# Three-stage attention decoder layer with a top-2 mixture-of-experts block

A Trainium2 kernel in raw Bass, and a series of changes to it. Each change is traced through the code, then its result is given.

The kernel runs 24 attention steps, eight 128-row tiles through each of self-attention, cross-attention and a rotary grouped attention, and then routes every row to two of eight experts. The tensor engine does projections, scores and expert matmuls, the scalar engine exponents, gates and PSUM copies, the vector engine softmax, residuals and routing, and gpsimd key expansion, row scales and indirect gathers. Routed rows are gathered from DRAM into `xg` in pairs, pass through an expert loop with a run-time trip count `last`, are kept in `eo`, stored to `y_d` by the sync engine and gathered back into `yg`. Each engine has its own instruction stream, and counted semaphores such as `g_gather`, `pe_h`, `d_hh`, `d_eo` and `y_out_s` order the reuse of banks and buffers between streams.

## The inputs

The reference program's inputs, by name, type and shape:

~~~text
x: float32 [16, 64, 128]
ctx_1024: float32 [16, 64, 128]
L0_attn_W1: float32 [128, 384]
L0_attn_b1: float32 [384]
L0_attn_W2: float32 [128, 128]
L0_attn_b2: float32 [128]
L0_xattn_wq: float32 [128, 128]
L0_xattn_bq: float32 [128]
L0_xattn_wk: float32 [128, 128]
L0_xattn_bk: float32 [128]
L0_xattn_wv: float32 [128, 128]
L0_xattn_bv: float32 [128]
L0_xattn_wo: float32 [128, 128]
L0_xattn_bo: float32 [128]
L0_ffn_norm1_w: float32 [128]
L0_ffn_Wq: float32 [128, 128]
L0_ffn_Wk: float32 [128, 32]
L0_ffn_Wv: float32 [128, 32]
L0_ffn_Wo: float32 [128, 128]
L0_ffn_norm2_w: float32 [128]
L0_ffn_router_w: float32 [128, 8]
L0_ffn_router_b: float32 [8]
L0_ffn_W1: float32 [8, 128, 512]
L0_ffn_b1: float32 [8, 512]
L0_ffn_W2: float32 [8, 128, 512]
L0_ffn_b2: float32 [8, 512]
L0_ffn_W3: float32 [8, 512, 128]
L0_ffn_b3: float32 [8, 128]
~~~

## The kernel

This version passes the check below. Parts that the changes do not touch are left out, as marked.

~~~python
from contextlib import ExitStack
import numpy as np
import concourse.bass as bass
from concourse import mybir
F32 = mybir.dt.float32
BF16 = mybir.dt.bfloat16
I32 = mybir.dt.int32
ALU = mybir.AluOpType
ACT = mybir.ActivationFunctionType
AX = mybir.AxisListType
P = 128
D = 128
S = 64
B = 16
NT = B * S // P
HD = 8
NP = 8
FF = 512
NE = 8
SCALE = float(HD) ** -0.5
STAGES = 3
STEPS = STAGES * NT
RT_EXP = 12
LN_EPS = 1e-5
RMS_EPS = 1e-6
NG = 26
NJ = 24
C_ID = 0
C_I2 = C_ID + P
C_MASK = C_I2 + S
C_COS = C_MASK + 512
C_SIN = C_COS + D
C_MA = C_SIN + D
C_M8 = C_MA + 2
C_IOTA = C_M8 + NP
C_TRI = C_IOTA + P
C_J = C_TRI + P
C_K = C_J + NG
C_LT = C_K + NE
C_P = C_LT + NE * NE
C_T = C_P + 1
C_ORD = C_T + 2 * NT
C_END = C_ORD + NE
def decoder_kernel(nc, t_in, consts, out):
    ctx = ExitStack()
    with ctx:
        def sb(name, shape, dt=F32):
            return ctx.enter_context(nc.sbuf_tensor(name, shape, dt))
        def sem(name):
            return ctx.enter_context(nc.semaphore(name))
        bank = [ctx.enter_context(nc.psum_tensor(f"bank{i}", [P, 512], F32)) for i in range(8)]
# ... lines 52 to 54 left out
        ps_v = ps_xt[:, 2 * P:3 * P]
        cst = sb("cst", [P, C_END])
        ident = cst[:, C_ID:C_ID + P]
        fold2 = cst[:, C_I2:C_I2 + S]
        mask_a = cst[:, C_MA:C_MA + 2]
        mask_p = cst[:, C_M8:C_M8 + NP]
        ident_bf = sb("ident_bf", [P, P], BF16)
        mask_bf = sb("mask_bf", [P, 512], BF16)
# ... lines 63 to 71 left out
        wx_raw = sb("wx_raw", [P, 4, D])
        wkv_raw = sb("wkv_raw", [P, 2, 32])
        w_q = sb("w_q", [P, 3, D])
        w_k = sb("w_k", [P, 3, D])
        w_v = sb("w_v", [P, 3, D])
        w_o = sb("w_o", [P, 3, D])
        bias_col = sb("bias_col", [P, 3, 3])
        bias_qa = sb("bias_qa", [P, 3, 2])
        bias_row = sb("bias_row", [P, 2, D])
        w_norm = sb("w_norm", [P, 2, D])
        rope_c = sb("rope_c", [P, D])
        rope_s = sb("rope_s", [P, D])
        xt = sb("xt", [P, 2, 2, P])
        q2 = sb("q2", [P, 3, 2, 2, S])
        kt = sb("kt", [P, 2, P])
        k2 = sb("k2", [P, 3, 2, NP, S])
        vbd = sb("vbd", [P, 4, 2, 4, 2, 17])
        s_sb = sb("s_sb", [P, 2, 512])
        p_sb = sb("p_sb", [P, 2, 512])
        pt_sb = sb("pt_sb", [P, 2, 512])
        smax = sb("smax", [P, 2, NP])
        rsum = sb("rsum", [P, 2, 2 * NP])
        o_sb = sb("o_sb", [P, 2, 2, NP, 2, HD])
        ot_sb = sb("ot_sb", [P, 2, P])
        res = sb("res", [P, 2, D])
        stats = sb("stats", [P, 2, 6])
        mv = sb("mv", [P, 2, 2])
        rstd = sb("rstd", [P, 2, 4])
        half_neg = sb("half_neg", [P, 1])
        all_in = sb("all_in", [P, 1])
        rope_a = sb("rope_a", [P, D])
        rope_b = sb("rope_b", [P, D])
        sq = sb("sq", [P, D])
        w1 = sb("w1", [P, NE, FF])
        w2 = sb("w2", [P, NE, FF])
        w3 = sb("w3", [P, NE, 4, D])
        rw = sb("rw", [P, NE])
        rb = sb("rb", [P, NE])
        b_raw = sb("b_raw", [NE, 2 * FF + D])
        b_hi = sb("b_hi", [NE, 2 * FF + D], BF16)
        b_mid = sb("b_mid", [NE, 2 * FF + D], BF16)
        b_lo = sb("b_lo", [NE, 2 * FF + D], BF16)
        b_row = sb("b_row", [3, NE, 2 * FF + D], BF16)
        xm = sb("xm", [P, NT, D])
        xmt = sb("xmt", [P, NT, D])
        logit = sb("logit", [P, NT, NE])
        rt = sb("rt", [P, 8, NT, NE])
        rv = sb("rv", [P, 8, NT])
        sel = sb("sel", [P, NT, NE], BF16)
        tri_bf = sb("tri_bf", [P, P], BF16)
        iota_bf = sb("iota_bf", [P, P], BF16)
        all1_bf = sb("all1_bf", [P, P], BF16)
        over = sb("over", [P, NE, NE])
        n_tiles = sb("n_tiles", [P, NE])
# ... lines 126 to 167 left out
        c_bqa = sem("c_bqa")
        c_rope = sem("c_rope")
        c_resb = sem("c_resb")
        c_bparts = sem("c_bparts")
        c_half = sem("c_half")
        c_hot = sem("c_hot")
# ... lines 174 to 199 left out
        d_xr = sem("d_xr")
        d_xm = sem("d_xm")
        g_k2 = sem("g_k2")
        g_rs = sem("g_rs")
        g_rq = sem("g_rq")
        d_fmv = sem("d_fmv")
        g_frs = sem("g_frs")
        d_ord = sem("d_ord")
        pe_rt_turn = sem("pe_rt_turn")
        a_rt_copy = sem("a_rt_copy")
        pe_lg = sem("pe_lg")
        d_lg = sem("d_lg")
        d_rt = sem("d_rt")
        a_rt = sem("a_rt")
        pe_rank = sem("pe_rank")
        pe_tok = sem("pe_tok")
        d_sel = sem("d_sel")
        d_ex = sem("d_ex")
        d_xs = sem("d_xs")
        d_hot = sem("d_hot")
        d_tok = sem("d_tok")
        xm_out = sem("xm_out")
        y_zero = sem("y_zero")
        y_out_s = sem("y_out_s")
        g_all = sem("g_all")
        g_gather = sem("g_gather")
        g_yg = [sem(f"g_yg{t}") for t in range(NT)]
        pe_xgt = sem("pe_xgt")
        a_xgt = sem("a_xgt")
        pe_h = sem("pe_h")
        a_silu = sem("a_silu")
        d_hh = sem("d_hh")
        pe_ht = sem("pe_ht")
        a_ht = sem("a_ht")
        pe_e = sem("pe_e")
        d_eo = sem("d_eo")
        d_acc = sem("d_acc")
        d_fin = sem("d_fin")
        xm_d = nc.dram_tensor("xm_scratch", (NT * P, D), F32, kind="Internal").ap()
        y_d = nc.dram_tensor("y_scratch", (NJ * P, D), F32, kind="Internal").ap()
        block = ctx.enter_context(nc.Block())
        def rstd_sum(n):
            return mv[:, n % 2, 0:1]
        def cnt_rs(n):
            return n + 1 if n < NT else (NT + 2 * (n - NT + 1) if n < 2 * NT else 3 * NT + (n - 2 * NT + 1))
        @block.sync
        def _(sp):
            tiles = "(t c) s e -> (c s) t e"
            sp.dma_start(x_tok[:, :, :], t_in["x"].rearrange(tiles, c=2)).then_inc(in_x, 16)
            sp.dma_start(w_raw[:, :], t_in["L0_attn_W1"]).then_inc(in_w, 16)
            sp.dma_start(w_o[:, 0, :], t_in["L0_attn_W2"]).then_inc(in_w, 16)
            b1 = t_in["L0_attn_b1"].rearrange("(h c d) -> c h d", c=3, d=HD)
            for c in range(3):
                sp.dma_start(bias_col[:, 0, c:c + 1], b1[c].rearrange("h (d u) -> h d u", u=1)).then_inc(in_b, 16)
            for c, n in enumerate(("bq", "bk", "bv")):
                sp.dma_start(bias_col[:, 1, c:c + 1],
                             t_in["L0_xattn_" + n].rearrange("(d u) -> d u", u=1)).then_inc(in_b, 16)
# ... lines 257 to 263 left out
            sp.dma_start(rb[:, :], t_in["L0_ffn_router_b"].rearrange("(a e) -> a e", a=1)
                         .to_broadcast([P, NE])).then_inc(in_moe, 16)
            sp.wait_ge(c_bparts, 5)
            for k, part in enumerate((b_hi, b_mid, b_lo)):
                sp.dma_start(b_row[k:k + 1, :, :], part[:, :]).then_inc(in_brow, 16)
            sp.wait_ge(c_zero, 7)
            sp.dma_start(y_d.rearrange("(a q) e -> q a e", q=P), eo[:, :, :]).then_inc(y_zero, 16)
# ... lines 271 to 273 left out
            sp.wait_ge(y_zero, 16)
            sp.wait_ge(d_ex, 1)
            last = sp.value_load(last_i[0:1, 0:1], min_val=NT - 1, max_val=NJ // 2 - 1)
            with sp.Fori(0, last + 1) as i:
# ... lines 278 to 281 left out
                sp.wait_ge(d_fin, t + 1)
                sp.dma_start(out.rearrange(tiles, c=2)[:, t, :], y_out[:, t, :]).then_inc(out_done, 16)
            sp.wait_ge(out_done, 16 * NT)
        MOE_LOADS = 16 * (2 + NE + 2)
        @block.gpsimd
        def _(pool):
            g = nc.gpsimd
            g.memset(half_neg[:, :], -0.5).then_inc(c_half, 1)
            pool.wait_ge(in_cst, 16)
            pool.wait_ge(in_w, 32)
            wv = w_raw[:, :].rearrange("e (h c d) -> e c h d", c=3, d=HD)
            for c, w in enumerate((w_q, w_k, w_v)):
                g.tensor_copy(w[:, 0, :].rearrange("e (h d) -> e h d", d=HD), wv[:, c]).then_inc(c_wq, 1)
            pool.wait_ge(in_b, 96)
            pool.wait_ge(c_zero, 6)
            for s in range(3):
                for a in range(2):
                    g.tensor_tensor(bias_qa[:, s, a:a + 1], bias_col[:, s, 0:1], mask_a[:, a:a + 1],
                                    ALU.mult).then_inc(c_bqa, 1)
            def first_residual():
                pool.wait_ge(in_x, 16)
                pool.wait_ge(in_w3rd, 16 * 11)
                g.tensor_tensor(res_b[:, 0, :, :], x_tok[:, :, :],
                                bias_row[:, 0:1, :].to_broadcast([P, NT, D]), ALU.add).then_inc(c_resb, 1)
            def late_setup():
                g.tensor_tensor(rope_c[:, :], cst[:, C_COS:C_COS + D], w_norm[:, 0, :], ALU.mult).then_inc(c_rope, 1)
                g.tensor_tensor(rope_s[:, :], cst[:, C_SIN:C_SIN + D], w_norm[:, 0, :], ALU.mult).then_inc(c_rope, 1)
                for i, w in enumerate((w_k, w_v)):
                    g.tensor_copy(w[:, 2, :].rearrange("e (g r d) -> e g r d", r=4, d=HD),
                                  wkv_raw[:, i, :].rearrange("e (g u d) -> e g u d", u=1, d=HD)
                                  .to_broadcast([P, 4, 4, HD])).then_inc(c_wq, 1)
                g.tensor_copy(b_hi[:, :], b_raw[:, :]).then_inc(c_bparts, 1)
                pool.wait_ge(c_bparts, 1)
                g.tensor_tensor(b_raw[:, :], b_raw[:, :], b_hi[:, :], ALU.subtract).then_inc(c_bparts, 1)
                pool.wait_ge(c_bparts, 2)
                g.tensor_copy(b_mid[:, :], b_raw[:, :]).then_inc(c_bparts, 1)
                pool.wait_ge(c_bparts, 3)
                g.tensor_tensor(b_raw[:, :], b_raw[:, :], b_mid[:, :], ALU.subtract).then_inc(c_bparts, 1)
                pool.wait_ge(c_bparts, 4)
                g.tensor_copy(b_lo[:, :], b_raw[:, :]).then_inc(c_bparts, 1)
            def expand_keys(n):
                pool.wait_ge(a_k, n + 1)
                if n >= 3:
                    pool.wait_ge(pe_s, 2 * (n - 2))
                g.tensor_tensor(
                    k2[:, n % 3, :, :, :],
                    kt[:, n % 2, :].rearrange("c (b u k) -> c b u k", b=2, u=1).to_broadcast([P, 2, NP, S]),
                    mask_p.rearrange("c (v p u) -> c v p u", v=1, u=1).to_broadcast([P, 2, NP, S]),
                    ALU.mult).then_inc(g_k2, 1)
            links = [0]
            def link():
                links[0] += 1
                pool.wait_ge(g_rq, links[0])
            def row_scale(n):
                s, i = n // NT, n % 2
                r = rstd[:, i, :]
                if s < 2:
                    pool.wait_ge(d_mv, n + 1)
                    if n >= 2:
                        pool.wait_ge(d_x, n - 1)
                        if n - 2 >= NT:
                            pool.wait_ge(d_ra, 2 * (n - 2 - NT + 1))
                    g.tensor_scalar(r[:, 0:1], mv[:, i, 1:2], LN_EPS, None, ALU.add).then_inc(g_rq, 1)
                    link()
                    g.tensor_tensor(r[:, 1:2], r[:, 0:1], half_neg[:, :], ALU.pow).then_inc(g_rs, 1)
                    if s == 1:
                        pool.wait_ge(g_rs, cnt_rs(n) - 1)
                        g.tensor_tensor(r[:, 2:3], r[:, 1:2], r[:, 1:2], ALU.mult).then_inc(g_rq, 1)
                        link()
                        g.tensor_tensor(r[:, 2:3], r[:, 2:3], mv[:, i, 1:2], ALU.mult).then_inc(g_rq, 1)
                        link()
                        g.tensor_scalar(r[:, 2:3], r[:, 2:3], RMS_EPS, None, ALU.add).then_inc(g_rq, 1)
                        link()
                        g.tensor_tensor(r[:, 3:4], r[:, 2:3], half_neg[:, :], ALU.pow).then_inc(g_rs, 1)
                else:
                    pool.wait_ge(a_sq, n - 2 * NT + 1)
                    pool.wait_ge(d_ra, 2 * NT)
                    if n - 2 >= 2 * NT:
                        pool.wait_ge(d_xm, n - 2 - 2 * NT + 1)
                    g.tensor_scalar(r[:, 0:1], rstd_sum(n), 1.0 / D, RMS_EPS, ALU.mult, ALU.add).then_inc(g_rq, 1)
                    link()
                    g.tensor_tensor(r[:, 1:2], r[:, 0:1], half_neg[:, :], ALU.pow).then_inc(g_rs, 1)
            def add_bias(n):
                if n < NT:
                    pool.wait_ge(d_x, n + 1)
                    g.tensor_tensor(res_b[:, 1, n, :], x1[:, n, :], bias_row[:, 1, :], ALU.add).then_inc(c_resb, 1)
            def last_scale(t):
                pool.wait_ge(d_fmv, t + 1)
                g.tensor_scalar(frstd[:, t, 0:1], fmv[:, t, 1:2], LN_EPS, None, ALU.add).then_inc(g_frs, 1)
                pool.wait_ge(g_frs, 2 * t + 1)
                g.tensor_tensor(frstd[:, t, 1:2], frstd[:, t, 0:1], half_neg[:, :], ALU.pow).then_inc(g_frs, 1)
            expand_keys(0)
            expand_keys(1)
            first_residual()
            for it in range(STEPS + 3):
                if it >= 3:
                    row_scale(it - 3)
                if it + 2 < STEPS:
                    expand_keys(it + 2)
                if it >= 4:
                    add_bias(it - 4)
                if it == 3:
                    late_setup()
            for t in range(NT):
                pool.wait_ge(d_res, 2 * NT + t + 1)
                g.tensor_tensor(base[:, t, :], h3[:, t, :], x2[:, t, :], ALU.add).then_inc(c_base, 1)
            pool.wait_ge(xm_out, 16 * NT)
            pool.wait_ge(d_tok, 1)
            for j in range(NG):
                pool.indirect_dma_start(xg[:, j, :], None, xm_d[:, :],
                                        bass.IndirectOffsetOnAxis(ap=tok_i[:, j:j + 1], axis=0)).then_inc(g_gather, 16)
                if j % 2 == 1:
                    pool.wait_ge(g_gather, 16 * (j + 1))
            last = pool.value_load(last_i[0:1, 0:1], min_val=NT - 1, max_val=NJ // 2 - 1)
            pool.wait_ge(y_out_s, last * 16 + 16)
            g.tensor_tensor(all_in[:, :], half_neg[:, :], half_neg[:, :], ALU.mult).then_inc(g_all, 1)
            pool.wait_ge(g_all, 1)
            for t in range(NT):
                for k in range(2):
                    pool.indirect_dma_start(yg[:, 2 * t + k, :], None, y_d[:, :],
                                            bass.IndirectOffsetOnAxis(ap=slot_i[:, k, t:t + 1], axis=0)).then_inc(g_yg[t], 16)
                if t >= 2:
                    last_scale(t - 2)
            last_scale(NT - 2)
            last_scale(NT - 1)
        @block.tensor
        def _(pe):
            mm = nc.tensor.matmul
            def turn(o, i, idn):
                return mm(o, i, idn, start=True, stop=True, is_transpose=True)
            def turn_x(n):
                s, t = n // NT, n % NT
                if s == 0:
                    pe.wait_ge(in_x, 16)
                elif s == 1:
                    pe.wait_ge(d_x, t + 1)
                    pe.wait_ge(in_ctx, 16)
                else:
                    pe.wait_ge(d_xr, 2 * (t + 1))
                if n >= 1:
                    pe.wait_ge(a_xt, n)
# ... lines 423 to 428 left out
            def project(n):
# ... lines 430 to 439 left out
                if n == 2 * NT:
                    pe.wait_ge(c_wq, 5)
                kv = xt[:, i, 1 if s == 1 else 0, :]
                mm(ps_qkv[:, 0:P], w_q[:, s, :], xt[:, i, 0, :], start=True, stop=True)
                mm(ps_qkv[:, P:2 * P], w_k[:, s, :], kv, start=True, stop=True)
                mm(ps_v, kv, w_v[:, s, :], start=True, stop=True).then_inc(pe_qkv, 1)
            def scores(n, b):
                m, i = 2 * n + b, n % 3
                if b == 0:
                    pe.wait_ge(a_q, 2 * (n + 1))
                    pe.wait_ge(g_k2, n + 1)
                if m >= 2:
                    pe.wait_ge(d_s, m - 1)
                mm(ps_score[b][:, :], ident_bf[:, :], mask_bf[:, :], start=True, stop=False)
                mm(ps_score[b][:, :], q2[:, i, b, :, :].rearrange("c a q -> c (a q)"),
                   k2[:, i, b, :, :].rearrange("c p k -> c (p k)"), start=False, stop=True).then_inc(pe_s, 1)
            def turn_p(n, b):
                m = 2 * n + b
                pe.wait_ge(a_p, m + 1)
                if m >= 2:
                    pe.wait_ge(a_pt, m - 1)
                for j in range(4):
                    k = turn(ps_pt[b][:, j * P:(j + 1) * P], p_sb[:, b, j * P:(j + 1) * P], ident)
                k.then_inc(pe_pt, 1)
            def values(n, b):
                m, i = 2 * n + b, n % 4
                pe.wait_ge(a_pt, m + 1)
                if b == 0:
                    pe.wait_ge(d_v, 4 * (n + 1))
                    if n >= 1:
                        pe.wait_ge(d_o, 2 * n)
                for j in range(4):
                    c = b * 136 + j * 34
                    k = mm(ps_o[:, c:c + 34], pt_sb[:, b, j * P:(j + 1) * P],
                           vbd[:, i, b, j, :, :].rearrange("k p c -> k (p c)"), start=True, stop=True)
                k.then_inc(pe_o, 1)
            def turn_o(n):
                i = n % 2
                pe.wait_ge(d_o, 2 * (n + 1))
                if n >= 1:
                    pe.wait_ge(d_res, n)
                for b in range(2):
                    k = mm(ps_y[:, b * S:(b + 1) * S], o_sb[:, i, b, :, :, :].rearrange("q p a d -> q (p a d)"),
                           fold2, start=True, stop=True)
                k.then_inc(pe_ot, 1)
            def out_proj(n):
                s, i = n // NT, n % 2
                pe.wait_ge(a_ot, n + 1)
                mm(ps_y[:, P:2 * P], ot_sb[:, i, :], w_o[:, s, :], start=True, stop=True).then_inc(pe_y, 1)
            def route_turn(h):
                for t in range(4 * h, 4 * h + 4):
                    pe.wait_ge(d_xm, t + 1)
                    k = turn(ps_pt[h][:, (t % 4) * P:(t % 4 + 1) * P], xm[:, t, :], ident)
                k.then_inc(pe_rt_turn, 1)
            def route_logits(h):
                pe.wait_ge(a_rt_copy, h + 1)
                pe.wait_ge(in_moe, MOE_LOADS)
                for t in range(4 * h, 4 * h + 4):
                    k = mm(ps_qkv[:, t * NE:(t + 1) * NE], xmt[:, t, :], rw[:, :], start=True, stop=True)
                k.then_inc(pe_lg, 1)
# ... lines 500 to 552 left out
            def turn_slots():
                for u in range(2):
                    k = turn(ps_xgt[:, u * P:(u + 1) * P], xs[:, u, :], ident)
                k.then_inc(pe_xgt, 1)
            def expert(j):
                return pe.value_load(ex_i[0:1, bass.ds(j, 1)], min_val=0, max_val=NE - 1)
            def up(u, e):
                for dst, w, c in ((ps_h1, w1, 0), (ps_h2, w2, FF)):
                    mm(dst[u][:, :], xgt[:, u, :], w[:, bass.ds(e, 1), :].rearrange("d a f -> d (a f)"),
                       start=True, stop=False)
                    k = mm(dst[u][:, :], ones_bf[:, :],
                           b_row[:, bass.ds(e, 1), c:c + FF].rearrange("d a f -> d (a f)"), start=False, stop=True)
                k.then_inc(pe_h, 1)
            def turn_h(u):
                for c in range(4):
                    k = turn(ps_ht[:, c * P:(c + 1) * P], hh[:, u, c * P:(c + 1) * P], ident)
                k.then_inc(pe_ht, 1)
            def down(u, e):
                dst = ps_e[u][:, 0:D]
                for c in range(4):
                    mm(dst, ht[:, u, c * P:(c + 1) * P], w3[:, bass.ds(e, 1), c, :].rearrange("d a f -> d (a f)"),
                       start=(c == 0), stop=False)
                mm(dst, ones_bf[:, :], b_row[:, bass.ds(e, 1), 2 * FF:2 * FF + D].rearrange("d a f -> d (a f)"),
                   start=False, stop=True).then_inc(pe_e, 1)
            pe.wait_ge(in_brow, 48)
            pe.wait_ge(in_moe, MOE_LOADS)
            pe.wait_ge(d_ex, 1)
            pe.wait_ge(d_tok, 1)
            ea, eb = expert(0), expert(1)
# ... lines 582 to 619 left out
        def _(act):
            A = nc.scalar.activation
            act.dma_start(cst[:, :], consts).then_inc(in_cst, 16)
            for c, n in enumerate(("wq", "wk", "wv", "wo")):
                act.dma_start(wx_raw[:, c, :], t_in["L0_xattn_" + n]).then_inc(in_wx, 16)
# ... lines 625 to 628 left out
            act.dma_start(w_o[:, 2, :], t_in["L0_ffn_Wo"]).then_inc(in_w3rd, 16)
            act.dma_start(wkv_raw[:, 0, :], t_in["L0_ffn_Wk"]).then_inc(in_w3rd, 16)
            act.dma_start(wkv_raw[:, 1, :], t_in["L0_ffn_Wv"]).then_inc(in_w3rd, 16)
            act.dma_start(b_raw[:, 0:FF], t_in["L0_ffn_b1"]).then_inc(in_w3rd, 16)
            act.dma_start(b_raw[:, FF:2 * FF], t_in["L0_ffn_b2"]).then_inc(in_w3rd, 16)
            act.dma_start(b_raw[:, 2 * FF:], t_in["L0_ffn_b3"]).then_inc(in_w3rd, 16)
            def copy_xt(n):
                act.wait_ge(pe_xt, n + 1)
                if n >= 2:
                    act.wait_ge(pe_qkv, n - 1)
                w = 2 if n // NT == 1 else 1
                A(xt[:, n % 2, 0:w, :].rearrange("c x t -> c (x t)"), ps_xt[:, 0:w * P], ACT.Copy).then_inc(a_xt, 1)
# ... lines 641 to 653 left out
            def exponent(n, b):
                m = 2 * n + b
                act.wait_ge(d_s, m + 1)
                if m >= 2:
                    act.wait_ge(pe_pt, m - 1)
                A(p_sb[:, b, :], s_sb[:, b, :], ACT.Exp, scale=SCALE).then_inc(a_p, 1)
            def copy_pt(n, b):
                m = 2 * n + b
                act.wait_ge(pe_pt, m + 1)
                if m >= 2:
                    act.wait_ge(pe_o, m - 1)
                A(pt_sb[:, b, :], ps_pt[b][:, :], ACT.Copy).then_inc(a_pt, 1)
            def copy_ot(n):
                s = n // NT
                act.wait_ge(pe_ot, n + 1)
                if n >= 2:
                    act.wait_ge(pe_y, n - 1)
                A(ot_sb[:, n % 2, :], ps_y[:, 0:P], ACT.Identity, bias=bias_col[:, s, 2:3]).then_inc(a_ot, 1)
            def square(n):
                t = n - 2 * NT
                act.wait_ge(d_res, n + 1)
                if t >= 1:
                    act.wait_ge(a_sq, t)
                if t >= 2:
                    act.wait_ge(g_rs, cnt_rs(n - 2))
                A(sq[:, :], h3[:, t, :], ACT.Square, accum_out=mv[:, n % 2, 0:1]).then_inc(a_sq, 1)
# ... lines 680 to 710 left out
            def copy_slots():
                A(xgt[:, :, :].rearrange("c u q -> c (u q)"), bank[7][:, 0:2 * P], ACT.Copy).then_inc(a_xgt, 1)
            def gate(u):
                A(silu[:, u, :], ps_h1[u][:, :], ACT.Silu).then_inc(a_silu, 1)
            def copy_ht(u):
                A(ht[:, u, :], bank[4][:, :], ACT.Copy).then_inc(a_ht, 1)
            act.wait_ge(pe_xgt, 1)
            copy_slots()
            for u in range(2):
                act.wait_ge(pe_h, u + 1)
                gate(u)
            act.wait_ge(pe_ht, 1)
            copy_ht(0)
            act.wait_ge(pe_xgt, 2)
            copy_slots()
            act.wait_ge(d_ex, 1)
            last = act.value_load(last_i[0:1, 0:1], min_val=NT - 1, max_val=NJ // 2 - 1)
            with act.Fori(0, last) as i:
                act.wait_ge(pe_h, 2 * i + 3)
                act.wait_ge(d_hh, 2 * i + 1)
                gate(0)
                act.wait_ge(pe_ht, 2 * i + 2)
                act.wait_ge(d_eo, 2 * i + 1)
                copy_ht(1)
                act.wait_ge(pe_h, 2 * i + 4)
                act.wait_ge(d_hh, 2 * i + 2)
                gate(1)
# ... lines 738 to 744 left out
        def _(dve):
            v = nc.vector
            def row_max(n, b):
                m = 2 * n + b
                dve.wait_ge(pe_s, m + 1)
                if m >= 2:
                    dve.wait_ge(d_s, m - 1)
                v.tensor_reduce(smax[:, b, :], ps_score[b][:, :].rearrange("q (p k) -> q p k", k=S),
                                AX.X, ALU.max).then_inc(d_mx, 1)
            def minus_max(n, b):
                m = 2 * n + b
                dve.wait_ge(d_mx, m + 1)
                if m >= 2:
                    dve.wait_ge(a_p, m - 1)
                v.tensor_tensor(s_sb[:, b, :].rearrange("q (p k) -> q p k", k=S),
                                ps_score[b][:, :].rearrange("q (p k) -> q p k", k=S),
                                smax[:, b, :].rearrange("q (p u) -> q p u", u=1).to_broadcast([P, NP, S]),
                                ALU.subtract).then_inc(d_s, 1)
            def copy_v(n):
                i = n % 4
                dve.wait_ge(pe_qkv, n + 1)
                if n == 0:
                    dve.wait_ge(c_zero, 6)
                if n >= 4:
                    dve.wait_ge(pe_o, 2 * (n - 3))
                for b in range(2):
                    for p2 in range(2):
                        v.tensor_copy(vbd[p2 * S:(p2 + 1) * S, i, b, :, p2, 0:16],
                                      ps_v[b * S:(b + 1) * S, :]
                                      .rearrange("k (j p c) -> k j p c", p=2, c=16)[:, :, p2, :]).then_inc(d_v, 1)
            def norm_o(n):
# ... lines 776 to 785 left out
                for a in range(2):
                    q = slice(a * S, (a + 1) * S)
                    v.tensor_tensor(o_sb[q, i, :, :, a, :], o[q, :, :, a * HD:(a + 1) * HD],
                                    rsum[q, i, :].rearrange("q (b p u) -> q b p u", b=2, u=1)
                                    .to_broadcast([S, 2, NP, HD]), ALU.mult).then_inc(d_o, 1)
            def add_res(n):
                s, t, i = n // NT, n % NT, n % 2
                dve.wait_ge(pe_y, n + 1)
                if s < 2:
                    dve.wait_ge(c_resb, 1 if s == 0 else t + 2)
                    if n >= 2:
                        dve.wait_ge(d_x, n - 1)
# ... lines 798 to 807 left out
            def finish(n):
                s, t, i = n // NT, n % NT, n % 2
                dve.wait_ge(g_rs, cnt_rs(n))
                if s < 2:
                    v.tensor_scalar((x1, x2)[s][:, t, :], res[:, i, :], mv[:, i, 0:1], rstd[:, i, 1:2],
                                    ALU.subtract, ALU.mult).then_inc(d_x, 1)
                if s == 1:
                    dve.wait_ge(d_x, n + 1)
                    if t == 0:
                        dve.wait_ge(c_rope, 2)
                    if t >= 1:
                        dve.wait_ge(d_xr, 2 * t)
                    for r, w in ((rope_a, rope_c), (rope_b, rope_s)):
                        v.scalar_tensor_tensor(r[:, :], x2[:, t, :], rstd[:, i, 3:4], w[:, :],
                                               ALU.mult, ALU.mult).then_inc(d_ra, 1)
                    dve.wait_ge(d_ra, 2 * (t + 1))
                    ra = rope_a[:, :].rearrange("q (h e) -> q h e", e=2)
                    rbb = rope_b[:, :].rearrange("q (h e) -> q h e", e=2)
                    half = D // 2
                    v.tensor_tensor(xr[:, t, 0:half], ra[:, :, 0], rbb[:, :, 1], ALU.subtract).then_inc(d_xr, 1)
                    v.tensor_tensor(xr[:, t, half:D], rbb[:, :, 0], ra[:, :, 1], ALU.add).then_inc(d_xr, 1)
                if s == 2:
                    v.scalar_tensor_tensor(xm[:, t, :], h3[:, t, :], rstd[:, i, 1:2], w_norm[:, 1, :],
                                           ALU.mult, ALU.mult).then_inc(d_xm, 1)
            v.memset(vbd[:, :, :, :, :, :], 0.0).then_inc(c_zero, 1)
            v.memset(o_sb[:, :, :, :, :, :], 0.0).then_inc(c_zero, 1)
# ... lines 834 to 841 left out
            v.tensor_copy(ident_bf[:, :], ident).then_inc(c_bf, 1)
            v.tensor_copy(mask_bf[:, :], cst[:, C_MASK:C_MASK + 512]).then_inc(c_bf, 1)
            v.tensor_copy(tri_bf[:, :], cst[:, C_TRI:C_TRI + P]).then_inc(c_hot, 1)
            v.tensor_copy(iota_bf[:, :], cst[:, C_IOTA:C_IOTA + P]).then_inc(c_hot, 1)
            copy_v(0)
            copy_v(1)
# ... lines 848 to 862 left out
            def link(ins):
                chain[0] += 1
                ins.then_inc(d_rt, 1)
                dve.wait_ge(d_rt, chain[0])
# ... lines 867 to 869 left out
            def bc(ap):
                return ap.rearrange("q (t u) -> q t u", u=1).to_broadcast(full)
# ... lines 872 to 876 left out
            def pick(src, vmax, one_hot):
                link(v.tensor_reduce(vmax, src, AX.X, ALU.max))
                link(v.tensor_tensor(rt[:, 0, :, :], src, bc(vmax), ALU.is_equal))
                link(v.tensor_tensor(rt[:, 1, :, :], rt[:, 0, :, :], order, ALU.mult))
                link(v.tensor_reduce(rv[:, 7, :], rt[:, 1, :, :], AX.X, ALU.max))
                link(v.tensor_tensor(one_hot, rt[:, 1, :, :], bc(rv[:, 7, :]), ALU.is_equal))
            pick(lg, rv[:, 0, :], rt[:, 2, :, :])
            link(v.scalar_tensor_tensor(rt[:, 3, :, :], rt[:, 2, :, :], -3.0e38, lg, ALU.mult, ALU.add))
            pick(rt[:, 3, :, :], rv[:, 1, :], rt[:, 4, :, :])
            link(v.tensor_tensor(rv[:, 2, :], rv[:, 1, :], rv[:, 0, :], ALU.subtract))
            assert chain[0] == RT_EXP, chain
            v.tensor_tensor(sel[:, :, :], rt[:, 2, :, :], rt[:, 4, :, :], ALU.add).then_inc(d_sel, 1)
            dve.wait_ge(a_rt, 1)
            link(v.tensor_scalar(rv[:, 4, :], rv[:, 3, :], 1.0, None, ALU.add))
            link(v.reciprocal(rv[:, 5, :], rv[:, 4, :]))
            link(v.tensor_tensor(rv[:, 6, :], rv[:, 3, :], rv[:, 5, :], ALU.mult))
            dve.wait_ge(pe_rank, 1)
            sq8 = [P, NE, NE]
            def rows(c, n):
                return cst[:, c:c + n].rearrange("q (u e) -> q u e", u=1)
            link(v.tensor_tensor(over[:, :, :],
                                 bank[6][:, NT * NE:NT * NE + NE].rearrange("q (e u) -> q e u", u=1).to_broadcast(sq8),
                                 rows(C_K, NE).to_broadcast(sq8), ALU.is_gt))
            link(v.tensor_reduce(n_tiles[:, :], over[:, :, :], AX.X, ALU.add))
            link(v.tensor_tensor(over[:, :, :], rows(C_LT, NE * NE).rearrange("q u (e f) -> q (u e) f", f=NE),
                                 n_tiles[:, :].rearrange("q (u e) -> q u e", u=1).to_broadcast(sq8), ALU.mult))
            link(v.tensor_reduce(first[:, :], over[:, :, :], AX.X, ALU.add))
            link(v.scalar_tensor_tensor(dest[:, :, :], first[:, :].rearrange("q (u e) -> q u e", u=1).to_broadcast(full),
                                        float(P), bank[6][:, 0:NT * NE].rearrange("q (t e) -> q t e", e=NE),
                                        ALU.mult, ALU.add))
            for k in range(2):
                link(v.tensor_tensor(rt[:, k, :, :], rt[:, 2 + 2 * k, :, :], dest[:, :, :], ALU.mult))
                link(v.tensor_reduce(slot_f[:, k, :], rt[:, k, :, :], AX.X, ALU.add))
            sf = slot_f[:, :, :].rearrange("q k t -> q (k t)")
# ... lines 911 to 916 left out
            link(v.tensor_tensor(hi_hot[:, :, :], rows(C_J, NG).to_broadcast(hot),
                                 part_f[:, 1, :].rearrange("q (c u) -> q c u", u=1).to_broadcast(hot), ALU.is_equal))
            v.tensor_scalar(hi_p[:, :, :], hi_hot[:, :, :], cst[:, C_P:C_P + 1], None, ALU.mult).then_inc(d_hot, 1)
            v.tensor_tensor(hi_t[:, :, :], hi_hot[:, :, :],
                            cst[:, C_T:C_T + 2 * NT].rearrange("q (c u) -> q c u", u=1).to_broadcast(hot),
                            ALU.mult).then_inc(d_hot, 1)
            dve.wait_ge(c_hot, 3)
            for c in range(2 * NT):
                v.tensor_scalar(lo_hot[:, c, :], iota_bf[:, :], part_f[:, 0, c:c + 1], None,
                                ALU.is_equal).then_inc(d_hot, 1)
            ex = [1, NJ, NE]
            link(v.tensor_tensor(ex_f[:, :, :], first[0:1, :].rearrange("q (u e) -> q u e", u=1).to_broadcast(ex),
                                 cst[0:1, C_J:C_J + NJ].rearrange("q (j u) -> q j u", u=1).to_broadcast(ex), ALU.is_le))
            link(v.tensor_reduce(ex_n[:, :], ex_f[:, :, :], AX.X, ALU.add))
            link(v.tensor_scalar(ex_i[:, :], ex_n[:, :], -1.0, None, ALU.add))
            link(v.scalar_tensor_tensor(last_i[:, 1:2], first[0:1, NE - 1:NE], -1.0, n_tiles[0:1, NE - 1:NE],
                                        ALU.add, ALU.add))
            v.tensor_scalar(last_i[:, 0:1], last_i[:, 1:2], 1, None, ALU.logical_shift_right).then_inc(d_ex, 1)
            dve.wait_ge(pe_tok, 1)
            v.tensor_copy(tok_i[:, :], bank[7][:, 0:NG]).then_inc(d_tok, 1)
            ps_h2, ps_e = [bank[1], bank[3]], [bank[5], bank[6]]
            def take_slots(j):
                v.tensor_scalar(xs[:, :, :], xg[:, bass.ds(j, 2), :], 0.0, None, ALU.add).then_inc(d_xs, 1)
            def hidden(u):
                v.tensor_tensor(hh[:, u, :], ps_h2[u][:, :], silu[:, u, :], ALU.mult).then_inc(d_hh, 1)
            def keep_out(u, j):
                v.tensor_scalar(eo[:, bass.ds(j, 1), :].rearrange("q a e -> q (a e)"), ps_e[u][:, 0:D],
                                0.0, None, ALU.add).then_inc(d_eo, 1)
            dve.wait_ge(g_gather, 32)
            take_slots(0)
            for u in range(2):
                dve.wait_ge(a_silu, u + 1)
                hidden(u)
            dve.wait_ge(g_gather, 64)
            dve.wait_ge(pe_xgt, 1)
            take_slots(2)
            dve.wait_ge(pe_e, 1)
            dve.wait_ge(y_zero, 16)
            keep_out(0, 0)
            dve.wait_ge(d_ex, 1)
            last = dve.value_load(last_i[0:1, 0:1], min_val=NT - 1, max_val=NJ // 2 - 1)
            with dve.Fori(0, last) as i:
                dve.wait_ge(a_silu, 2 * i + 3)
                dve.wait_ge(pe_ht, 2 * i + 1)
                hidden(0)
                dve.wait_ge(a_silu, 2 * i + 4)
                dve.wait_ge(pe_ht, 2 * i + 2)
                hidden(1)
                dve.wait_ge(g_gather, 32 * i + 96)
                dve.wait_ge(pe_xgt, i + 2)
                take_slots(2 * i + 4)
                dve.wait_ge(pe_e, 2 * i + 2)
                keep_out(1, 2 * i + 1)
                dve.wait_ge(pe_e, 2 * i + 3)
                keep_out(0, 2 * i + 2)
            dve.wait_ge(pe_e, 2 * last + 2)
            keep_out(1, 2 * last + 1)
            fin = [2 * NT]
            def step(ins):
                fin[0] += 1
                ins.then_inc(d_st, 1)
                dve.wait_ge(d_st, fin[0])
            def normalise(t):
                dve.wait_ge(g_frs, 2 * (t + 1))
                v.tensor_scalar(y_out[:, t, :], acc[:, t, :], fmv[:, t, 0:1], frstd[:, t, 1:2],
                                ALU.subtract, ALU.mult).then_inc(d_fin, 1)
            dve.wait_ge(c_base, NT)
            for t in range(NT):
                dve.wait_ge(g_yg[t], 32)
                step(v.scalar_tensor_tensor(acc[:, t, :], yg[:, 2 * t, :], rv[:, 5, t:t + 1], base[:, t, :],
                                            ALU.mult, ALU.add))
                step(v.scalar_tensor_tensor(acc[:, t, :], yg[:, 2 * t + 1, :], rv[:, 6, t:t + 1], acc[:, t, :],
                                            ALU.mult, ALU.add))
                step(v.bn_stats(fstats[:, t, :], acc[:, t, :]))
                v.bn_aggr(fmv[:, t, :], fstats[:, t, :]).then_inc(d_fmv, 1)
# ... lines 992 to 994 left out
def _consts():
# ... lines 996 to 1003 left out
    ang = (r % S).astype(np.float32)[:, None] * theta[None, :].astype(np.float32)
    c[:, C_COS:C_COS + P] = np.repeat(np.cos(ang), 2, axis=1)
    c[:, C_SIN:C_SIN + P] = np.repeat(np.sin(ang), 2, axis=1)
    c[r, C_MA + (r // HD) % 2] = 1
    c[r, C_M8 + r // (2 * HD)] = 1
    c[:, C_IOTA:C_IOTA + P] = r
    c[:, C_TRI:C_TRI + P] = r[:, None] < r[None, :]
# ... lines 1011 to 1018 left out
def kernel(**inputs):
# ... lines 1020 to 1023 left out
    for name, a in inputs.items():
        a = np.ascontiguousarray(a)
        arrays["in_" + name] = a
        t_in[name] = nc.dram_tensor("in_" + name, a.shape, mybir.dt.from_np(a.dtype), kind="ExternalInput").ap()
    arrays["in_consts"] = _consts()
    consts = nc.dram_tensor("in_consts", (P, C_END), F32, kind="ExternalInput").ap()
    out = nc.dram_tensor("out", (B, S, D), F32, kind="ExternalOutput").ap()
# ... lines 1031 to 1034 left out
~~~

## The check

Each version is built for the chip and then run in the instruction-level simulator with its race detector on. The run must end, and the outputs must be finite and agree with the reference within bounds. A version can fail by a data race (a PSUM bank conflict among them), a semaphore race, a deadlock, NaN or inf, wrong values, a read of memory that it has not written, or a refusal by the build. The simulator fills memory that was never written with NaN and refuses most reads of bytes that still belong to an earlier tile.

## Change 1, to the kernel above

~~~diff
--- before.py
+++ after.py
@@ -944,15 +944,14 @@
                                 0.0, None, ALU.add).then_inc(d_eo, 1)
             dve.wait_ge(g_gather, 32)
             take_slots(0)
-            for u in range(2):
-                dve.wait_ge(a_silu, u + 1)
-                hidden(u)
             dve.wait_ge(g_gather, 64)
             dve.wait_ge(pe_xgt, 1)
             take_slots(2)
-            dve.wait_ge(pe_e, 1)
+            for u in range(2):
+                dve.wait_ge(a_silu, u + 1)
+                dve.wait_ge(pe_h, 2 * u + 2)
+                hidden(u)
             dve.wait_ge(y_zero, 16)
-            keep_out(0, 0)
             dve.wait_ge(d_ex, 1)
             last = dve.value_load(last_i[0:1, 0:1], min_val=NT - 1, max_val=NJ // 2 - 1)
             with dve.Fori(0, last) as i:
~~~

The change moves the two `hidden` calls before the vector engine's loop behind `take_slots(2)`, adds a wait on `pe_h` to each, and drops `keep_out(0, 0)` with its wait on `pe_e`. Two things are to be checked: whether `pe_h` can reach `2 * u + 2` before `hidden(u)` has run, and whether `d_eo` and slot 0 of `eo` still get what their waiters and readers need.

`up` adds 1 to `pe_h` per call. The scalar engine waits for `pe_h, u + 1` before its loop and for `2 * i + 3` and `2 * i + 4` inside it, so counts 3 and 4 belong to the second pair of blocks. For u = 0 the new wait asks for 2, which the first pair supplies, and `hidden(0)` brings `d_hh` to 1.

For u = 1 it asks for 4. That is the second pair's `up` with u = 1, which overwrites `ps_h2[1]`, `bank[3]`, where `hidden(1)` has yet to read the first pair's product. This `up`, like the `turn_h` that reads the second half of `hh`, needs `d_hh` at 2, and the second increment is `hidden(1)` itself. The vector engine waits for `pe_h` 4 while the tensor engine, no further than 3, waits for `d_hh` 2.

A second fault lies in `d_eo`. The scalar loop needs 1 before `copy_ht(1)`, and the vector loop needs the later `gate(1)` before its first `keep_out`; slot 0 gets no expert output. `hidden(1)` stands before that loop, so its circle closes first.

Verdict: it deadlocks.

Result: the version deadlocked.

~~~text
DeadlockException: Deadlock detected!
simulate(): machine quiescent with 7 timeline(s) still parked — deadlock:
  Core 0: DVE waits for PE, PE waits for DVE.
  The program has branches, so an instruction said to be still to come may never run.
  Core 0: DVE is stuck at I-3993 (TensorTensor, kernel.py:941): pe_h (Sem183) is 3 and must be >= 4. PE I-2156 (Matmult, kernel.py:563) adds 1 on each pass of its loop, and PE is stuck in that loop at I-2158; 1 more instruction would add to it.
  Core 0: PE is stuck at I-2158 (EventSemaphore, just before kernel.py:411): d_hh (Sem185) is 1 and must be >= 2. DVE I-3993 (TensorTensor, kernel.py:941) would add 1, but DVE is stuck at it; 2 more instructions would add to it.
[cut]
~~~

## Change 2, to the kernel above

~~~diff
--- before.py
+++ after.py
@@ -394,8 +394,6 @@
                     pool.wait_ge(g_gather, 16 * (j + 1))
             last = pool.value_load(last_i[0:1, 0:1], min_val=NT - 1, max_val=NJ // 2 - 1)
             pool.wait_ge(y_out_s, last * 16 + 16)
-            g.tensor_tensor(all_in[:, :], half_neg[:, :], half_neg[:, :], ALU.mult).then_inc(g_all, 1)
-            pool.wait_ge(g_all, 1)
             for t in range(NT):
                 for k in range(2):
                     pool.indirect_dma_start(yg[:, 2 * t + k, :], None, y_d[:, :],
~~~

The change removes the small multiply into `all_in` and the wait on `g_all` that stood between the wait on `y_out_s` and the gathers into `yg`. Two things are to be checked: whether the wait for `last * 16 + 16` on `y_out_s` by itself orders every gather behind all stores to `y_d`, and whether no other instruction relies on `all_in` or `g_all`.

The sync engine waits for `y_zero` and then enters `with sp.Fori(0, last + 1) as i:`. The gpsimd wait asks for `last * 16 + 16`, which is 16 for each of `last + 1` trips, or 192 at the largest `last` of 11. A DMA counts 16 when all of it has landed, so this total leaves no store's share to be covered by another's. The Trainium skill's DMA page says that a semaphore wait happens on the issuing sequencer before dispatch. The indirect gathers follow that wait in the gpsimd stream, so each is issued with every store landed. The removed multiply read `half_neg` twice and touched neither `y_d` nor `yg`.

`g_all` took its increment from that multiply and was consumed by `pool.wait_ge(g_all, 1)` on the same engine; both lines go together. `all_in` was the multiply's output. The gathers' operands are `yg`, `y_d` and `slot_i`, and their completions go to `g_yg[t]`, where the vector engine still waits for 32, two gathers of 16. No wait loses its increment.

Verdict: it passes the check.

Result: the version passed the check.

## Change 3, on top of change 2

~~~diff
--- before.py
+++ after.py
@@ -98,7 +98,6 @@
         mv = sb("mv", [P, 2, 2])
         rstd = sb("rstd", [P, 2, 4])
         half_neg = sb("half_neg", [P, 1])
-        all_in = sb("all_in", [P, 1])
         rope_a = sb("rope_a", [P, D])
         rope_b = sb("rope_b", [P, D])
         sq = sb("sq", [P, D])
@@ -960,7 +959,7 @@
                 dve.wait_ge(a_silu, 2 * i + 4)
                 dve.wait_ge(pe_ht, 2 * i + 2)
                 hidden(1)
-                dve.wait_ge(g_gather, 32 * i + 96)
+                dve.wait_ge(g_gather, 32 * i + 66)
                 dve.wait_ge(pe_xgt, i + 2)
                 take_slots(2 * i + 4)
                 dve.wait_ge(pe_e, 2 * i + 2)
~~~

The change deletes the buffer `all_in` and lowers the loop's wait on `g_gather` before `take_slots(2 * i + 4)` from `32 * i + 96` to `32 * i + 66`. Two things are to be checked: whether no remaining instruction names `all_in`, and whether a count of `32 * i + 66` means that slots `2 * i + 4` and `2 * i + 5` of `xg` have landed in full.

In the version it starts from, the wait on `y_out_s` is followed directly by gathers whose operands are `yg`, `y_d` and `slot_i`. The multiply that wrote `all_in` is already absent there, so the deleted declaration of 4 bytes per partition takes no operand away. The first place holds.

Each gather into `xg` adds 16 to `g_gather`, and `take_slots(2 * i + 4)` reads two slots through `bass.ds(j, 2)`. At i = 0 those are slots 4 and 5, complete when gathers 0 to 5 have given 96. The wait now asks for 66. Gpsimd's `pool.wait_ge(g_gather, 16 * (j + 1))` runs only for odd j: it passes at 64, and gathers 4 and 5 are then issued with no wait between them.

The Trainium skill's DMA page says that all 16 engines of a software-generated DMA post their own +1, and that only the full count means landed data. Two such posts, from gather 4 or from gather 5, lift 64 to 66. The wait names neither gather's completion, and `pe_xgt` at 2 concerns earlier slots. `take_slots(4)` can read `xg` while both gathers are still writing it.

Verdict: it fails with a semaphore race.

Result: the version failed with a semaphore race.

~~~text
SemaphoreRace: DVE (I-4030) waits for semaphore $172 g_gather >= 66, which can be met by Pool (I-494) (incremented it to 80) and also by Pool (I-494) (incremented it to 80), Pool (I-497) (incremented it to 96), Pool (I-501) (incremented it to 112), Pool (I-504) (incremented it to 128), Pool (I-508) (incremented it to 144), Pool (I-511) (incremented it to 160), Pool (I-515) (incremented it to 176), Pool (I-518) (incremented it to 192), Pool (I-522) (incremented it to 208), Pool (I-525) (incremented it to 224), Pool (I-529) (incremented it to 240), Pool (I-532) (incremented it to 256), Pool (I-539) (incremented it to 288): on hardware the wait may pass after either.
~~~

## Change 4, on top of change 2

This one passes the check and is taken as given; a later change starts from it.

~~~diff
--- before.py
+++ after.py
@@ -98,7 +98,6 @@
         mv = sb("mv", [P, 2, 2])
         rstd = sb("rstd", [P, 2, 4])
         half_neg = sb("half_neg", [P, 1])
-        all_in = sb("all_in", [P, 1])
         rope_a = sb("rope_a", [P, D])
         rope_b = sb("rope_b", [P, D])
         sq = sb("sq", [P, D])
@@ -221,7 +220,6 @@
         xm_out = sem("xm_out")
         y_zero = sem("y_zero")
         y_out_s = sem("y_out_s")
-        g_all = sem("g_all")
         g_gather = sem("g_gather")
         g_yg = [sem(f"g_yg{t}") for t in range(NT)]
         pe_xgt = sem("pe_xgt")
~~~

## Change 5, on top of change 4

~~~diff
--- before.py
+++ after.py
@@ -958,7 +958,7 @@
                 dve.wait_ge(a_silu, 2 * i + 4)
                 dve.wait_ge(pe_ht, 2 * i + 2)
                 hidden(1)
-                dve.wait_ge(g_gather, 32 * i + 96)
+                dve.wait_ge(g_gather, 32 * i + 66)
                 dve.wait_ge(pe_xgt, i + 2)
                 take_slots(2 * i + 4)
                 dve.wait_ge(pe_e, 2 * i + 2)
~~~

The change lowers the count of `g_gather` for which the vector engine's loop waits before `take_slots(2 * i + 4)` from `32 * i + 96` to `32 * i + 66`. Two things are to be checked: whether that count implies that both gathers into the `xg` slots being read have completed, and whether the gpsimd wait after every second gather keeps later gathers' increments out of that count.

Gather j writes slot j of `xg` and adds 16 to `g_gather`. `take_slots(2 * i + 4)` reads slots `2 * i + 4` and `2 * i + 5`, so both have landed only when `2 * i + 6` gathers have counted, a total of `32 * i + 96`. At i = 0 the new wait asks for 66, which is 30 short: 64 from gathers 0 to 3, plus 2. The Trainium skill's DMA page has each of 16 engines post +1 for its own share, so 2 posts say nothing about the remaining 30.

The gpsimd wait stands under `if j % 2 == 1:`. After gather 3 it holds until 64, then gathers 4 and 5 are issued back to back, and the next hold, for 96, comes after gather 5. That keeps gather 6 from being issued early, but it does not separate 4 from 5.

Posts from either can cross 66, so the wait may pass on gather 4, on gather 5 or on one post from each. `take_slots(4)` then reads `xg` slots that the gathers are still filling.

Verdict: it fails with a semaphore race.

Result: the version failed with a semaphore race.

~~~text
SemaphoreRace: DVE (I-4030) waits for semaphore $171 g_gather >= 66, which can be met by Pool (I-494) (incremented it to 80) and also by Pool (I-494) (incremented it to 80), Pool (I-497) (incremented it to 96), Pool (I-501) (incremented it to 112), Pool (I-504) (incremented it to 128), Pool (I-508) (incremented it to 144), Pool (I-511) (incremented it to 160), Pool (I-515) (incremented it to 176), Pool (I-518) (incremented it to 192), Pool (I-522) (incremented it to 208), Pool (I-525) (incremented it to 224), Pool (I-529) (incremented it to 240), Pool (I-532) (incremented it to 256), Pool (I-539) (incremented it to 288): on hardware the wait may pass after either.
~~~

## Change 6, to the kernel above

~~~diff
--- before.py
+++ after.py
@@ -303,22 +303,22 @@
                 pool.wait_ge(in_w3rd, 16 * 11)
                 g.tensor_tensor(res_b[:, 0, :, :], x_tok[:, :, :],
                                 bias_row[:, 0:1, :].to_broadcast([P, NT, D]), ALU.add).then_inc(c_resb, 1)
-            def late_setup():
-                g.tensor_tensor(rope_c[:, :], cst[:, C_COS:C_COS + D], w_norm[:, 0, :], ALU.mult).then_inc(c_rope, 1)
-                g.tensor_tensor(rope_s[:, :], cst[:, C_SIN:C_SIN + D], w_norm[:, 0, :], ALU.mult).then_inc(c_rope, 1)
-                for i, w in enumerate((w_k, w_v)):
-                    g.tensor_copy(w[:, 2, :].rearrange("e (g r d) -> e g r d", r=4, d=HD),
-                                  wkv_raw[:, i, :].rearrange("e (g u d) -> e g u d", u=1, d=HD)
+            def late_setup(i):
+                if i < 2:
+                    r, c = ((rope_c, C_COS), (rope_s, C_SIN))[i]
+                    g.tensor_tensor(r[:, :], cst[:, c:c + D], w_norm[:, 0, :], ALU.mult).then_inc(c_rope, 1)
+                elif i < 4:
+                    g.tensor_copy((w_k, w_v)[i - 2][:, 2, :].rearrange("e (g r d) -> e g r d", r=4, d=HD),
+                                  wkv_raw[:, i - 2, :].rearrange("e (g u d) -> e g u d", u=1, d=HD)
                                   .to_broadcast([P, 4, 4, HD])).then_inc(c_wq, 1)
-                g.tensor_copy(b_hi[:, :], b_raw[:, :]).then_inc(c_bparts, 1)
-                pool.wait_ge(c_bparts, 1)
-                g.tensor_tensor(b_raw[:, :], b_raw[:, :], b_hi[:, :], ALU.subtract).then_inc(c_bparts, 1)
-                pool.wait_ge(c_bparts, 2)
-                g.tensor_copy(b_mid[:, :], b_raw[:, :]).then_inc(c_bparts, 1)
-                pool.wait_ge(c_bparts, 3)
-                g.tensor_tensor(b_raw[:, :], b_raw[:, :], b_mid[:, :], ALU.subtract).then_inc(c_bparts, 1)
-                pool.wait_ge(c_bparts, 4)
-                g.tensor_copy(b_lo[:, :], b_raw[:, :]).then_inc(c_bparts, 1)
+                else:
+                    if i > 4:
+                        pool.wait_ge(c_bparts, i - 4)
+                    part = (b_hi, b_mid, b_lo)[(i - 4) // 2]
+                    if i % 2 == 0:
+                        g.tensor_copy(part[:, :], b_raw[:, :]).then_inc(c_bparts, 1)
+                    else:
+                        g.tensor_tensor(b_raw[:, :], b_raw[:, :], part[:, :], ALU.subtract).then_inc(c_bparts, 1)
             def expand_keys(n):
                 pool.wait_ge(a_k, n + 1)
                 if n >= 3:
@@ -380,8 +380,8 @@
                     expand_keys(it + 2)
                 if it >= 4:
                     add_bias(it - 4)
-                if it == 3:
-                    late_setup()
+                if 3 <= it < 12:
+                    late_setup(it - 3)
             for t in range(NT):
                 pool.wait_ge(d_res, 2 * NT + t + 1)
                 g.tensor_tensor(base[:, t, :], h3[:, t, :], x2[:, t, :], ALU.add).then_inc(c_base, 1)
@@ -392,6 +392,7 @@
                                         bass.IndirectOffsetOnAxis(ap=tok_i[:, j:j + 1], axis=0)).then_inc(g_gather, 16)
                 if j % 2 == 1:
                     pool.wait_ge(g_gather, 16 * (j + 1))
+            pool.wait_ge(d_ex, 1)
             last = pool.value_load(last_i[0:1, 0:1], min_val=NT - 1, max_val=NJ // 2 - 1)
             pool.wait_ge(y_out_s, last * 16 + 16)
             g.tensor_tensor(all_in[:, :], half_neg[:, :], half_neg[:, :], ALU.mult).then_inc(g_all, 1)
~~~

The change spreads `late_setup` over nine gpsimd iterations, one instruction each, and adds a wait on `d_ex` before gpsimd loads `last_i`. Two things are to be checked: whether `c_rope`, `c_wq` and `c_bparts` still reach the counts their waiters need without a cycle of waits, and whether each step on `b_raw` waits for the `c_bparts` count of the step before it.

The loop runs 27 iterations, so `3 <= it < 12` issues all nine steps. `c_rope` reaches 2 at it = 4. `finish(8)`, which waits for it, also needs the `g_rs` count from `row_scale(8)` at it = 11, later in the same stream. `c_wq` reaches 5 at it = 6, where `expand_keys(8)` needs step 8's keys; only `project` at step 16 waits for 5. `c_bparts` reaches 5 at it = 11. It holds the sync engine's `b_row` loads and the zeroing of `y_d`, which the tensor and vector engines await in the expert phase, after attention. The added `d_ex` wait is met: the vector stream issues that increment before the `d_tok` one, which gpsimd has already awaited.

On `b_raw`, step 4 copies it into `b_hi` after the loads awaited in `first_residual`. Steps 5 to 8 wait for `i - 4`, that is 1, 2, 3 and 4, each the count after its predecessor. `(i - 4) // 2` selects `b_hi`, `b_hi`, `b_mid`, `b_mid`, `b_lo`, with copies at even i and subtractions at odd i. The interleaved scales, keys and biases write `rstd`, `k2` and `res_b`.

Verdict: it passes the check.

Result: the version passed the check.
